# A change to a kernel

A Trainium2 kernel in raw Bass. Each change is traced through the code before it is run; then its result is given, and at the end why.

## The inputs

From the reference program:

~~~python
kernel_name = 'mk_gnn_ffn_d2_gnn_r16_3c8294'
~~~

The reference program's inputs, by name, type and shape:

~~~text
x: float32 [3125, 256]
src: int32 [53125]
dst: int32 [53125]
edge_type_3: int32 [53125]
edge_weight: float32 [53125]
L0_gnn_Win: float32 [256, 256]
L0_gnn_b_in: float32 [256]
L0_gnn_Wq: float32 [3, 256, 256]
L0_gnn_bq: float32 [3, 256]
L0_gnn_Wk: float32 [3, 256, 256]
L0_gnn_bk: float32 [3, 256]
L0_gnn_Wv: float32 [3, 256, 256]
L0_gnn_bv: float32 [3, 256]
L0_gnn_Eemb: float32 [3, 3, 256]
L0_gnn_Wo: float32 [3, 256, 256]
L0_gnn_bo: float32 [3, 256]
L0_gnn_ln_g: float32 [3, 256]
L0_gnn_ln_b: float32 [3, 256]
L0_gnn_W1: float32 [256, 256]
L0_gnn_b1: float32 [256]
L0_gnn_W2: float32 [256, 256]
L0_gnn_b2: float32 [256]
L0_ffn_router_w: float32 [32, 256]
L0_ffn_router_b: float32 [32]
L0_ffn_W1: float32 [32, 256, 64]
L0_ffn_b1: float32 [32, 64]
L0_ffn_W2: float32 [32, 64, 256]
L0_ffn_b2: float32 [32, 256]
L1_gnn_Ws: float32 [4, 256, 64]
L1_gnn_bs: float32 [4, 64]
L1_gnn_aw: float32 [4, 129]
L1_gnn_ab: float32 [4]
L1_ffn_Wr: float32 [256, 8]
L1_ffn_br: float32 [8]
L1_ffn_W1: float32 [8, 256, 512]
L1_ffn_b1: float32 [8, 512]
L1_ffn_W2: float32 [8, 512, 256]
L1_ffn_b2: float32 [8, 256]
L1_ffn_gamma: float32 [256]
L1_ffn_beta: float32 [256]
~~~

## The kernel

This version passes the check below. Parts that the changes do not touch are left out, as marked.

~~~python
from contextlib import ExitStack, contextmanager
import numpy as np
import concourse.bass as bass
from concourse import mybir
F32, BF16, I32 = mybir.dt.float32, mybir.dt.bfloat16, mybir.dt.int32
ALU = mybir.AluOpType
ACT = mybir.ActivationFunctionType
AX = mybir.AxisListType
P = 128
N, D, E = 3125, 256, 53125
H, DH, LAYERS = 4, 64, 3
NODE_TILES = -(-N // P)
# ... lines 13 to 24 left out
TILES = -(-E // MOST)
# ... lines 26 to 60 left out
def phase(nc, title, *names):
    sems = {}
    for name in names:
        name, _, many = name.partition("*")
        name, _, producer = name.partition("+")
        made = [nc.alloc_semaphore(f"{title}_{name}{i}") for i in range(int(many or 1))]
        sems[name] = made if many else made[0]
        if producer:
            engine = {"pe": nc.tensor, "act": nc.scalar, "dve": nc.vector, "pool": nc.gpsimd, "sp": nc.sync}[producer]
            for sem in made:
                engine.sem_inc(sem, FREE)
# ... lines 72 to 94 left out
def build(nc, t, out):
# ... lines 96 to 114 left out
    with ctx:
        def sb(name, shape, dt=F32, stack=ctx):
            return stack.enter_context(nc.sbuf_tensor(name, list(shape), dt))
        def pb(stack, name, shape, dt=F32):
            return stack.enter_context(nc.psum_tensor(name, list(shape), dt))
# ... lines 120 to 132 left out
        ones_b = sb("ones_b", (P, P), BF16)
# ... lines 134 to 170 left out
def edge_sort(nc, t, sb, pb, g):
    hid, ident, iota_w, valid, eps, kv = (g[k] for k in ("hid", "ident", "iota_w", "valid", "eps", "kv"))
    before_b, ones_b, xy_d, na_d, nb_d = (g[k] for k in ("before_b", "ones_b", "xy_d", "na_d", "nb_d"))
# ... lines 174 to 176 left out
    with ExitStack() as st:
# ... lines 178 to 183 left out
        before, ones, zeros = s("before", (P, P)), s("ones", (P, P)), s("zeros", (P, TILES))
# ... lines 185 to 194 left out
        with ExitStack() as own_st, phase(
                nc, "count", "loaded", "x_loaded", "const_ready", "filled", "zero_ready", "split", "parts", "hot*2",
# ... lines 197 to 217 left out
            def _(pool):
                pool.memset(ones_b[:, :], 1.0)
# ... lines 220 to 234 left out
            def _(v):
# ... lines 236 to 243 left out
                with v.Fori(0, EC // (2 * G16)) as i:
                    for j in range(2):
                        v.wait_ge(m.counted[j], i + FREE)
                        cols = bass.ds((i * 2 + j) * G16, G16)
                        v.tensor_tensor(hot_hi[:, j, :, :], bc(iota_b[:, 0:HI], 1, G16), bc(hi_b[:, cols], 2, HI), ALU.is_equal).then_inc(m.hot[j], 1)
                        v.tensor_tensor(hot_lo[:, j, :, :], bc(iota_b[:, :], 1, G16), bc(lo_b[:, cols], 2, LO), ALU.is_equal).then_inc(m.hot[j], 1)
# ... lines 250 to 252 left out
            def _(pe):
                pe.wait_ge(m.const_ready, 1)
                pe.matmul(hist[0:HI, 0:CHAINS * LO], zeros_b[:, 0:HI], zeros_b[:, :], start=True, stop=False)
                with pe.Fori(0, EC // (2 * G16)) as i:
                    for j in range(2):
                        pe.wait_ge(m.hot[j], i * 2 + 2)
# ... lines 259 to 264 left out
        with ExitStack() as own_st, phase(nc, "tables", "step", "row_sums", "carried", "most_ready", "spread", "node_ready", "stored",
# ... lines 266 to 287 left out
            def _(v):
# ... lines 289 to 305 left out
                v.sem_inc(m.row_sums, 1)
# ... lines 307 to 324 left out
                v.sem_inc(m.most_ready, 1)
# ... lines 326 to 350 left out
                v.sem_inc(m.node_ready, 1)
# ... lines 352 to 375 left out
        with ExitStack() as ps_st, phase(
                nc, "place", "const_ready", "hot*2", "turned", "hotT_ready", "same_ready", "masked", "counted", "place_ready", "high_ready",
# ... lines 378 to 436 left out
            def _(v):
                def hot(i, j, turns, old=False):
                    cols = bass.ds(i * CHAINS, CHAINS)
                    v.tensor_tensor(hot_hi[:, j, :, :], bc(iota_b[:, 0:HI], 1, CHAINS), bc(hi_b[:, cols], 2, HI), ALU.is_equal).then_inc(m.hot[j], 1)
                    if old:
                        v.wait_ge(m.picked, i - 1)
                    v.tensor_tensor(hot_lo[:, j, :, :], bc(iota_b[:, :], 1, CHAINS), bc(lo_b[:, cols], 2, LO), ALU.is_equal).then_inc(m.hot[j], 1)
                    v.wait_ge(m.hot[j], turns * 3 + 2)
                    v.tensor_tensor(hot_kind[:, j, :, :, :], bc(hot_lo[:, j, :, :], 2, 2), bc(kind[:, cols, :], 3, LO),
                                    ALU.mult).then_inc(m.hot[j], 1)
# ... lines 447 to 456 left out
                def turn(it, j):
# ... lines 458 to 461 left out
                    hot(i + 1, 1 - j, it + j, old)
# ... lines 463 to 471 left out
                hot(0, 0, 0)
# ... lines 473 to 489 left out
            def _(pe):
# ... lines 491 to 494 left out
                def turn(it, j):
# ... lines 496 to 516 left out
                    pe.wait_ge(m.hot[1 - j], (it + j) * 3 + 3)
# ... lines 518 to 520 left out
                pe.wait_ge(m.hot[0], 3)
# ... lines 522 to 527 left out
            def _(pool):
                last_row = pool.to_reg(XY - 1)
                with pool.Fori(0, TURNS // 2) as it:
                    for j in range(2):
                        pool.wait_ge(m.packed[j], it * 3 + 3)
                        pool.sem_inc(m.turn, 1)
# ... lines 534 to 539 left out
        with ExitStack() as own_st, phase(nc, "cut", "step", "hot_ready", "light_ready", "below_ready", "heavies_ready", "shift_ready", "shifted",
# ... lines 541 to 543 left out
            hot = own("hot_tile", (P, 4, TILES), BF16)
# ... lines 545 to 562 left out
            def _(pe):
                for u in range(NODE_TILES):
                    pe.wait_ge(m.hot_ready, u + 1)
                    pe.matmul(light_ps[:, 0:TILES], ones_b[:, :], hot[:, u % 4, :], start=u == 0, stop=u == NODE_TILES - 1).then_inc(m.light_ready, 1)
                for u in range(NODE_TILES):
                    pe.wait_ge(m.below_ready, u + 1)
                    pe.matmul(heavy_ps[:, 0:TILES], ones_b[:, :], hot[:, u % 4, :], start=u == 0, stop=u == NODE_TILES - 1).then_inc(m.heavies_ready, 1)
# ... lines 570 to 598 left out
            def _(v):
# ... lines 600 to 604 left out
                for u in range(NODE_TILES):
                    if u >= 4:
                        v.wait_ge(m.light_ready, u - 3)
                    v.tensor_scalar(hot[:, u % 4, :], iota[:, :], node_a[:, u, 1:2], node_a[:, u, 2:3], ALU.is_equal, ALU.mult).then_inc(m.hot_ready, 1)
# ... lines 609 to 615 left out
                v.sem_inc(m.shift_ready, 1)
                for u in range(NODE_TILES):
                    if u >= 4:
                        v.wait_ge(m.heavies_ready, u - 3)
                    v.tensor_scalar(hot[:, u % 4, :], done_h[:, :], node_a[:, u, 3:4], None, ALU.is_ge).then_inc(m.below_ready, 1)
                    if u == 3:
# ... lines 622 to 624 left out
                        v.sem_inc(m.row_done, 1)
                        then(v.tensor_copy(moved[0:GT, 0:GROUPS], row_i[0:GT, 0, :]))
                        then(v.tensor_single_scalar(row_i[0:GT, 1, :], moved[0:GT, 0:GROUPS], 1.0, ALU.add))
                        v.sem_inc(m.row_done, 1)
# ... lines 629 to 648 left out
                v.sem_inc(m.rows_ready, 1)
# ... lines 650 to 653 left out
                v.sem_inc(m.used, 1)
# ... lines 655 to 679 left out
def normalize(v, c, src, dst, stats, mv, std, rstd, eps, m, meanwhile=None):
# ... lines 681 to 684 left out
    v.sem_inc(m.turn, 1)
# ... lines 686 to 701 left out
def hidden_in(nc, t, sb, pb, g):
    x, ident, eps, x_d, perm_d, node_pos = g["hid"], g["ident"], g["eps"], g["x_d"], g["perm_d"], g["node_pos"]
    rows = g["kv"][:, :, :, :].rearrange("p a b c -> p (a b c)")[:, 0:NODE_TILES * HROW].rearrange("p (u c) -> p u c", c=HROW)
    with ExitStack() as st:
# ... lines 706 to 711 left out
        with phase(nc, "hid", "loaded", "turn", "ln_step", "std_ready", "banks_ready", "copied", "prod_ready", "stored+dve",
                   "x_added", "x_stored", "ends_loaded", "scattered") as (block, m):
# ... lines 714 to 725 left out
            def _(v):
# ... lines 727 to 738 left out
                with v.Fori(0, CHUNKS - 1) as c:
# ... lines 740 to 743 left out
                    v.sem_inc(m.turn, 1)
# ... lines 745 to 748 left out
            def _(pool):
                last_row = pool.to_reg(NP_ - 1)
                for c in range(CHUNKS):
# ... lines 752 to 756 left out
                    for u in range(CT):
                        if u % 2 == 0:
                            pool.wait_ge(m.stored, c * 3 + (u // 2 + 1 + FREE))
                        pool.indirect_dma_start(perm_d, bass.IndirectOffsetOnAxis(ap=node_pos[:, c * CT + u:c * CT + u + 1], axis=0),
                                                rows[:, c * CT + u, :], None, bounds_check=last_row,
                                                oob_is_err=False).then_inc(m.scattered, 16)
                pool.memset(g["totals"][:, :, :], 0.0)
                pool.wait_ge(m.scattered, NODE_TILES * 16)
# ... lines 765 to 931 left out
def attention_edges(nc, t, sb, pb, g):
# ... lines 933 to 935 left out
    with ExitStack() as st:
# ... lines 937 to 953 left out
        with phase(nc, "ae", "idx_ready", "turn", f"kv_loaded*{SETS}", "q_ready", "sel_ready", "kT_ready", "kT_copied",
# ... lines 955 to 957 left out
            def _(pool):
                last_row = pool.to_reg(NP_ - 1)
                def step(b, n, k):
                    pool.wait_ge(m.idx_ready, b - SETS + 2 if after(b, SETS) else 1)
                    pool.sem_inc(m.turn, 1)
# ... lines 963 to 968 left out
            def _(act):
# ... lines 970 to 974 left out
                def select(b, k):
                    if after(b, FEW):
                        act.wait_ge(m.weights_ready, (b - FEW) * 2 + 2)
                        act.sem_inc(m.turn, 1)
# ... lines 979 to 987 left out
                def destinations(b, k):
                    if after(b, 2) and (not isinstance(b, int) or b + SETS - 2 < BATCHES):
                        act.wait_ge(m.sums_ready, b - 1)
                        act.sem_inc(m.turn, 1)
# ... lines 992 to 1121 left out
def node_update(nc, t, sb, pb, g, layer):
    hid, eps, totals, types_d = g["hid"], g["eps"], g["totals"], g["types_d"]
    with ExitStack() as st:
# ... lines 1125 to 1132 left out
        with phase(nc, "nu", "wo_loaded", "bo_loaded", "ln_loaded", "ew_ready", "ew_done", "types_loaded", "hid_back", "used", "added+dve", "turn",
# ... lines 1134 to 1166 left out
            def _(v):
# ... lines 1168 to 1172 left out
                with v.Fori(0, CHUNKS) as c:
# ... lines 1174 to 1180 left out
                    v.sem_inc(m.turn, 1)
# ... lines 1182 to 1188 left out
            def _(act):
                def finish(c):
                    deviations(act, c, mv, std, eps, m)
                    act.wait_ge(m.shifted, c + 1)
                    act.sem_inc(m.turn, 1)
# ... lines 1194 to 1196 left out
def adjustment(nc, t, sb, pb, g):
    x, hid, ident, x_d, y_d, pos_node = (g[k] for k in ("x", "hid", "ident", "x_d", "y_d", "pos_node"))
    moved = g["kv"][:, :, :, :].rearrange("p a b c -> p (a b c)")[:, 0:NODE_TILES * D].rearrange("p (u d) -> p u d", d=D)
    with ExitStack() as st:
# ... lines 1201 to 1205 left out
        with phase(nc, "ad", "loaded", "x_loaded", "banks_ready", "copied+act", "u_ready", "relu_ready+act", "prod_ready+pe",
                   "biased+dve", "scattered*2", "moved_loaded*5") as (block, m):
            @block.sync
            def _(sp):
# ... lines 1210 to 1212 left out
                for j in range(2):
                    sp.wait_ge(m.scattered[j], (CHUNKS + 1 - j) // 2 * CT * 16)
# ... lines 1215 to 1218 left out
            def _(pool):
                last_row = pool.to_reg(NP_ - 1)
                for c in range(CHUNKS):
                    for u in range(CT):
                        if u % 2 == 0:
                            pool.wait_ge(m.biased, c * 3 + (u // 2 + 1 + FREE))
                        pool.indirect_dma_start(y_d, bass.IndirectOffsetOnAxis(ap=pos_node[:, c * CT + u:c * CT + u + 1], axis=0),
                                                y[:, c % 2, u, :], None, bounds_check=last_row, oob_is_err=False).then_inc(m.scattered[c % 2], 16)
# ... lines 1227 to 1241 left out
            def _(v):
                v.wait_ge(m.loaded, 64)
                v.wait_ge(m.x_loaded, 16)
                for c in range(CHUNKS):
                    if c >= 2:
                        v.wait_ge(m.scattered[c % 2], c // 2 * CT * 16)
# ... lines 1248 to 1272 left out
                    pe.wait_ge(m.relu_ready, c * 4 + (4 + FREE))
                    pe.wait_ge(m.biased, c * 3 + FREE)
                    for u in range(CT):
                        for k in range(2):
                            last = pe.matmul(prod[:, u // 2, (u % 2) * D:(u % 2 + 1) * D], u1T[:, k, u * P:(u + 1) * P],
                                             a2w[:, k, :], start=k == 0, stop=k == 1)
                        if u % 2 or u == CT - 1:
                            last.then_inc(m.prod_ready, 1)
                transposes(0)
                pe.wait_ge(m.loaded, 64)
                for c in range(CHUNKS):
                    chunk(c, c + 1 < CHUNKS)
def expert_logits(nc, t, sb, pb, g):
    x, hid, ident, eps, expert = (g[k] for k in ("x", "hid", "ident", "eps", "expert"))
    with ExitStack() as st:
        def s(name, shape, dt=F32):
            return sb("el_" + name, shape, dt, st)
        rw, rb = s("rw", (P, 2, EX0)), s("rb", (P, EX0))
        stats, mv, std, rstd = ln_buffers(s)
        xnT = s("xnT", (P, 2, CN))
        banks, lg_ps = pb(st, "el_banks", (P, 3, 512)), pb(st, "el_lg", (P, 512))
        with phase(nc, "el", "loaded", "turn", "ln_step", "std_ready", "banks_ready", "copied", "logits_ready",
                   "biased") as (block, m):
            @block.sync
            def _(sp):
                sp.dma_start(rw[:, :, :], t["router_w"]).then_inc(m.loaded, 16)
                sp.dma_start(rb[:, :], t["router_b"]).then_inc(m.loaded, 16)
            @block.vector
            def _(v):
                def norm(c):
                    if c:
                        v.wait_ge(m.ln_step, c * 4)
                    normalize(v, c, lambda u: x[:, c * CT + u, :], hid[:, c * CT:(c + 1) * CT, :], stats, mv, std, rstd, eps, m)
                def logits(c):
                    v.wait_ge(m.logits_ready, c + 1)
                    v.tensor_tensor(expert[:, c * CT:(c + 1) * CT, :], lg_ps[:, 0:CT * EX0].rearrange("p (u e) -> p u e", u=CT),
                                    bc(rb[:, :], 1, CT), ALU.add).then_inc(m.biased, 1)
                norm(0)
                v.wait_ge(m.loaded, 32)
                for c in range(CHUNKS):
                    if c + 1 < CHUNKS:
                        norm(c + 1)
                    logits(c)
            @block.scalar
            def _(act):
                deviations(act, 0, mv, std, eps, m)
                for c in range(CHUNKS):
                    if c:
                        act.wait_ge(m.logits_ready, c)
                    copy_transposed(act, c, banks, xnT, m.banks_ready, m.copied)
                    if c + 1 < CHUNKS:
                        deviations(act, c + 1, mv, std, eps, m)
            @block.tensor
            def _(pe):
                pe.wait_ge(m.loaded, 32)
                for c in range(CHUNKS):
                    pe.wait_ge(m.ln_step, c * 4 + 4)
                    if c:
                        pe.wait_ge(m.copied, c * 3)
                    transposed(pe, hid[:, c * CT:(c + 1) * CT, :], banks, ident, m.banks_ready)
                    if c:
                        pe.wait_ge(m.biased, c)
                    for u in range(CT):
                        pe.wait_ge(m.copied, c * 3 + (u // 2 + 1))
                        for k in range(2):
                            last = pe.matmul(lg_ps[:, u * EX0:(u + 1) * EX0], xnT[:, k, u * P:(u + 1) * P], rw[:, k, :],
                                             start=k == 0, stop=k == 1)
                    last.then_inc(m.logits_ready, 1)
def expert_sort(nc, t, sb, pb, g):
    hid, expert, slot, before_b, ones_b, xs_d, xt_d = (g[k] for k in ("hid", "expert", "slot", "before_b", "ones_b", "xs_d", "xt_d"))
    U = NODE_TILES
    SPLIT = (slice(0, 13), slice(13, U))
    with ExitStack() as st:
        def s(name, shape, dt=F32):
            return sb("es_" + name, shape, dt, st)
        iota, tcol = s("iota", (P, EX0)), s("tcol", (P, 1))
        best, first = s("best", (P, U)), s("first", (P, U))
        eq, hot = s("eq", (P, U, EX0)), s("hot", (P, U, EX0), BF16)
        given = s("given", (P, U + 1, EX0))
        tiles, t_end, s_base = s("tiles", (P, EX0)), s("t_end", (P, EX0)), s("s_base", (P, EX0))
# ... lines 1353 to 1360 stand in the diff
                sp.dma_start(tcol[:, :], t["c_tcol"]).then_inc(m.loaded, 16)
                sp.wait_ge(m.table_ready, 1)
                sp.dma_start(xt_d.unsqueeze(1), own_i[:, :]).then_inc(m.table_stored, 16)
                sp.wait_ge(m.table_stored, 16)
                sp.dma_start(g["tile_expert"][0:1, :], xt_d.unsqueeze(0)).then_inc(m.table_loaded, 16)
                sp.wait_ge(m.table_loaded, 16)
            @block.tensor
            def _(pe):
                pe.wait_ge(m.hot_ready, 1)
                for b, us in enumerate(SPLIT):
                    rows = hot[:, us, :].rearrange("p u e -> p (u e)")
# ... lines 1372 to 1377 stand in the diff
                def then(ins):
                    done[0] += 1
                    ins.then_inc(m.step, 1)
                    v.wait_ge(m.step, done[0])
                v.wait_ge(m.loaded, 32)
                then(v.tensor_single_scalar(iota[:, :], iota[:, :], -float(EX0), ALU.add))
                then(v.tensor_reduce(best[:, :], expert[:, :, :], axis=AX.X, op=ALU.max))
                then(v.tensor_tensor(eq[:, :, :], expert[:, :, :], bc(best[:, :], 2, EX0), ALU.is_equal))
                then(v.tensor_tensor(expert[:, :, :], eq[:, :, :], bc(iota[:, :], 1, U), ALU.mult))
                then(v.tensor_reduce(first[:, :], expert[:, :, :], axis=AX.X, op=ALU.min))
                v.tensor_tensor(hot[:, :, :], bc(first[:, :], 2, EX0), bc(iota[:, :], 1, U), ALU.is_equal).then_inc(m.hot_ready, 1)
                then(v.memset(given[:, 0, :], 0.0))
                then(v.memset(zeros[:, :], 0.0))
                v.wait_ge(m.counted, 4)
                for u in range(U):
                    b = u // 13
                    cols = slice((u - b * 13) * EX0, (u - b * 13 + 1) * EX0)
                    then(v.tensor_tensor(given[:, u + 1, :], given[:, u, :], total[:, b, cols], ALU.add))
                then(v.tensor_single_scalar(tiles[:, :], given[:, U, :], float(P - 1), ALU.add))
                then(v.tensor_copy(tiles_i[:, :], tiles[:, :]))
                then(v.tensor_single_scalar(tiles_i[:, :], tiles_i[:, :], 7, ALU.logical_shift_right))
                then(v.tensor_copy(tiles[:, :], tiles_i[:, :]))
                then(v.tensor_tensor_scan(t_end[:, :], tiles[:, :], zeros[:, :], 0.0, ALU.add, ALU.add))
                then(v.tensor_tensor(ended[:, :], t_end[:, :], bc(tcol[:, 0], 1, EX0), ALU.is_le))
                then(v.tensor_reduce(own[:, :], ended[:, :], axis=AX.X, op=ALU.add))
                v.tensor_single_scalar(own_i[:, :], own[:, :], float(EX0 - 1), ALU.min).then_inc(m.table_ready, 1)
                then(v.tensor_tensor(s_base[:, :], t_end[:, :], tiles[:, :], ALU.subtract))
                then(v.tensor_single_scalar(s_base[:, :], s_base[:, :], float(P), ALU.mult))
                then(v.tensor_tensor(eq[:, :, :], given[:, 0:U, :], bc(s_base[:, :], 1, U), ALU.add))
                for b, us in enumerate(SPLIT):
                    n = us.stop - us.start
                    then(v.tensor_tensor(expert[:, us, :], eq[:, us, :], ahead[:, b, 0:n * EX0].rearrange("p (u e) -> p u e", e=EX0), ALU.add))
                then(v.tensor_tensor(eq[:, :, :], expert[:, :, :], hot[:, :, :], ALU.mult))
                then(v.tensor_reduce(first[:, :], eq[:, :, :], axis=AX.X, op=ALU.add))
                v.tensor_copy(slot[:, :], first[:, :]).then_inc(m.slot_ready, 1)
            @block.gpsimd
            def _(pool):
                pool.wait_ge(m.slot_ready, 1)
# ... lines 1416 to 1421 stand in the diff
    with ExitStack() as st:
        def s(name, shape, dt=F32):
            return sb("et_" + name, shape, dt, st)
        w = s("w", (P, XSETS, XW))
        xs, xT = s("xs", (P, XSETS, D)), s("xT", (P, 2, 2, P))
        hs = s("hs", (H0 + 1, 2, P))
        o = s("o", (P, XSETS, D))
        xT_ps, h_ps, o_ps = pb(st, "et_xTp", (P, 2, 512)), pb(st, "et_hp", (P, 2, 512)), pb(st, "et_op", (P, 2, 512))
        with phase(nc, "et", f"w_loaded*{XSETS}", f"x_loaded*{XSETS}", "ones_ready", "xT_ready", "xT_copied", "h_ready", "relu_ready",
                   "o_ready", "o_done", "turn", f"stored*{XSETS}") as (block, m):
            @block.sync
            def _(sp):
                experts = []
                def step(b, n, k):
                    if k == 0:
                        experts[:] = nc.values_load_multi_w_load_instructions(
                            tile_expert[0:1, bass.ds(b, XSETS)], engines=(mybir.EngineType.SP,), min_val=0, max_val=EX0 - 1,
                            skip_runtime_bounds_check_because="the table is clamped to the experts where it is made")[1]
                    if after(b, XSETS):
                        sp.wait_ge(m.o_ready, b - XSETS + 1)
                    sp.dma_start(xs[:, k, :], xs_d[bass.ds(b * P, P), :]).then_inc(m.x_loaded[k], 16)
                    sp.dma_start(w[:, k, :], t["EW"][bass.ds(experts[k], 1)].rearrange("a p c -> p (a c)")).then_inc(m.w_loaded[k], 16)
                batches(sp, 0, XTILES, XSETS, step, XSETS)
            @block.scalar
            def _(act):
                def copy(b, k):
                    act.wait_ge(m.xT_ready, b + 1)
                    if after(b, 2):
                        act.wait_ge(m.h_ready, b - 1)
                    act.activation(xT[:, k % 2, :, :], xT_ps[:, k % 2, 0:D].rearrange("p (k n) -> p k n", n=P), ACT.Copy).then_inc(m.xT_copied, 1)
                def step(b, n, k):
                    if not isinstance(b, int) or b + 1 < XTILES:
                        copy(b + 1, k + 1)
                    act.wait_ge(m.h_ready, b + 1)
                    if after(b, 2):
                        act.wait_ge(m.o_ready, b - 1)
                    act.activation(hs[0:H0, k % 2, :], h_ps[0:H0, k % 2, 0:P], ACT.Relu, bias=w[0:H0, k, XW - 1:XW]).then_inc(m.relu_ready, 1)
                copy(0, 0)
                batches(act, 0, XTILES - 1, XSETS, step, XSETS)
                step(XTILES - 1, None, (XTILES - 1) % XSETS)
            @block.gpsimd
            def _(pool):
                def step(b, n, k):
                    pool.wait_ge(m.o_done, b + 1)
                    pool.sem_inc(m.turn, 1)
                    pool.dma_start(xo_d[bass.ds(b * P, P), :], o[:, k, :]).then_inc(m.stored[k], 16)
                batches(pool, 0, XTILES, XSETS, step, XSETS)
                for k in range(XSETS):
                    pool.wait_ge(m.stored[k], XTILES // XSETS * 16)
            @block.vector
            def _(v):
                v.memset(hs[H0:H0 + 1, :, :], 1.0).then_inc(m.ones_ready, 1)
                def step(b, n, k):
                    v.wait_ge(m.o_ready, b + 1)
                    if after(b, XSETS):
                        v.wait_ge(m.stored[k], n * 16)
                    v.tensor_single_scalar(o[:, k, :], o_ps[:, k % 2, 0:D], 0.0, ALU.max).then_inc(m.o_done, 1)
                batches(v, 0, XTILES, XSETS, step, XSETS)
            @block.tensor
            def _(pe):
                def transposes(b, n, k):
                    pe.wait_ge(m.x_loaded[k], n * 16 + 16)
                    if after(b, 2):
                        pe.wait_ge(m.xT_copied, b - 1)
                    for i in range(2):
                        last = pe.transpose(xT_ps[:, k % 2, i * P:(i + 1) * P], xs[:, k, i * P:(i + 1) * P], ident[:, :])
                    last.then_inc(m.xT_ready, 1)
                def hidden(b, n, k):
                    pe.wait_ge(m.w_loaded[k], n * 16 + 16)
                    pe.wait_ge(m.xT_copied, b + 1)
                    if after(b, 2):
                        pe.wait_ge(m.relu_ready, b - 1)
                    for i in range(2):
                        last = pe.matmul(h_ps[0:H0, k % 2, 0:P], w[:, k, i * H0:(i + 1) * H0], xT[:, k % 2, i, :], start=i == 0, stop=i == 1)
                    last.then_inc(m.h_ready, 1)
                def outs(b, k):
                    pe.wait_ge(m.relu_ready, b + 1)
                    if after(b, 2):
                        pe.wait_ge(m.o_done, b - 1)
                    pe.matmul(o_ps[:, k % 2, 0:D], hs[:, k % 2, :], w[0:H0 + 1, k, 2 * H0:2 * H0 + D], start=True, stop=True).then_inc(m.o_ready, 1)
# ... lines 1502 to 1529 left out
def features(nc, t, sb, pb, g):
    x, ident, eps, f_d, as_d, node_pos = (g[k] for k in ("x", "ident", "eps", "f_d", "as_d", "node_pos"))
    with ExitStack() as st:
# ... lines 1533 to 1542 left out
        with phase(nc, "fe", "loaded", "turn", "ln_step", "std_ready", "banks_ready", "copied", "prod_ready", "biased+dve", "weighted",
                   "wa_ready", "dots_ready", "rows_ready+dve", "rows_stored+sp", "scattered") as (block, m):
# ... lines 1545 to 1554 left out
            def _(pool):
                last_row = pool.to_reg(NP_ - 1)
                pool.memset(g["totals"][:, :, :], 0.0)
                for u in range(NODE_TILES):
                    if u % CT == 0:
                        pool.wait_ge(m.rows_ready, u // CT * 2 + (2 + FREE))
                    pool.indirect_dma_start(as_d, bass.IndirectOffsetOnAxis(ap=node_pos[:, u:u + 1], axis=0), a_src[:, u, :], None,
                                            bounds_check=last_row, oob_is_err=False).then_inc(m.scattered, 16)
                pool.wait_ge(m.scattered, NODE_TILES * 16)
            @block.vector
            def _(v):
# ... lines 1566 to 1593 left out
                with v.Fori(0, CHUNKS - 1) as c:
                    v.wait_ge(m.banks_ready, c * 3 + 3)
                    v.sem_inc(m.turn, 1)
# ... lines 1597 to 1628 left out
def source_scores(nc, t, sb, pb, g):
    as_d, parts_d, a_placed = g["as_d"], g["parts_d"], g["a_placed"]
    COLS = NP_ * H // P
    with ExitStack() as st:
        whole, parts = sb("ss_whole", (P, 2, COLS), F32, st), sb("ss_parts", (P, 3, COLS), BF16, st)
        with phase(nc, "ss", "loaded", "step", "stored", "placed") as (block, m):
# ... lines 1635 to 1644 left out
            def _(v):
# ... lines 1646 to 1652 left out
                v.sem_inc(m.step, 1)
def pooling_edges(nc, t, sb, pb, g):
# ... lines 1655 to 1657 left out
    with ExitStack() as st:
# ... lines 1659 to 1672 left out
        with phase(nc, "pe", "loaded", "const_ready", "turn", "idx_ready", f"feat_loaded*{SETS}", "src_ready", "edge_step",
# ... lines 1674 to 1676 left out
            def _(pool):
                last_row = pool.to_reg(NP_ - 1)
                def step(b, n, k):
                    pool.wait_ge(m.idx_ready, b - SETS + 2 if after(b, SETS) else 1)
                    pool.sem_inc(m.turn, 1)
# ... lines 1682 to 1691 left out
            def _(act):
                def select(b, k):
                    if after(b, FEW):
                        act.wait_ge(m.weights_ready, b - FEW + 1)
                        act.sem_inc(m.turn, 1)
# ... lines 1697 to 1706 left out
                def destinations(b, k):
                    if after(b, 2) and (not isinstance(b, int) or b + SETS - 2 < BATCHES):
                        act.wait_ge(m.sums_ready, b - 1)
                        act.sem_inc(m.turn, 1)
# ... lines 1711 to 1810 left out
def pooled_nodes(nc, t, sb, pb, g):
# ... lines 1812 to 1814 left out
    with ExitStack() as st:
# ... lines 1816 to 1821 left out
        with phase(nc, "pn", "rows_ready", "row_step", "banks_ready", "divided", "scattered", f"moved_loaded*{CHUNKS}", "turn", "added", "ln_step",
                   "std_ready", "cols_ready") as (block, m):
            @block.sync
            def _(sp):
                sp.wait_ge(m.scattered, NODE_TILES * 16)
# ... lines 1827 to 1830 left out
            def _(pool):
                last_row = pool.to_reg(NP_ - 1)
                for u in range(NODE_TILES):
                    pool.wait_ge(m.divided, u + 1)
                    pool.indirect_dma_start(p_d, bass.IndirectOffsetOnAxis(ap=pos_node[:, u:u + 1], axis=0), hid[:, u, :], None,
                                            bounds_check=last_row, oob_is_err=False).then_inc(m.scattered, 16)
# ... lines 1837 to 1895 left out
def routed_ffn(nc, t, sb, pb, g, out):
    x, hid, ident, eps, node_sum = (g[k] for k in ("x", "hid", "ident", "eps", "node_sum"))
    with ExitStack() as st:
# ... lines 1899 to 2001 left out
        with phase(nc, "rf", "loaded", "hb_ready", "turn", "banks_ready", "copied+act", "h_ready", "gelu_ready+act", "prod_ready",
# ... lines 2003 to 2012 left out
            def _(pool):
                with pool.Fori(0, CHUNKS) as c:
                    pool.wait_ge(m.copied, c * 3 + FREE)
                    pool.sem_inc(m.turn, 1)
# ... lines 2017 to 2160 left out
~~~

## The check

Each version is built for the chip and then run in the instruction-level simulator with its race detector on. The run must end, and the outputs must be finite and agree with the reference within bounds. A version can fail by a data race, a semaphore race, a deadlock, NaN or inf, wrong values, a read of memory that it has not written, or a refusal by the build. The simulator fills memory that was never written with NaN and refuses most reads of bytes that still belong to an earlier tile. The race detector takes semaphore waits and drains, with what follows from them, as order. Queue order serves between TensorE's matmuls and transposes, except in the row-tile case below; on another engine it does not order a compute instruction's write after an earlier compute instruction's read, whatever the distance. It also counts as data races, when nothing orders them, two engines on one PSUM bank and 32-partition quadrant, reads included; two matmuls from different row tiles of one tiling mode into one bank and quadrant; and two Pool instructions in which different Q7 cores both read or both write the same 16 partitions, the cores being counted from each operand's start partition. A wait on an engine's compute instruction covers its earlier compute instructions. Most reads of SBUF or PSUM bytes last written under another tensor's name are refused, padding included.

## Change 1, to the kernel above

~~~diff
--- before.py
+++ after.py
@@ -1353,8 +1353,10 @@
         tiles_i, zeros = s("tiles_i", (P, EX0), I32), s("zeros", (P, EX0))
         ended, own, own_i = s("ended", (P, EX0)), s("own", (P, 1)), s("own_i", (P, 1), I32)
         ahead, total = pb(st, "es_ahead", (P, 2, 512)), pb(st, "es_total", (P, 2, 512))
+        spare = pb(st, "es_spare", (P, 512))
+        BUSY = 48
         with phase(nc, "es", "loaded", "hot_ready", "counted", "step", "slot_ready", "table_ready", "table_stored", "table_loaded",
-                   "scattered") as (block, m):
+                   "scattered", "most_issued") as (block, m):
             @block.sync
             def _(sp):
                 sp.dma_start(iota[:, :], t["c_iota_e"]).then_inc(m.loaded, 16)
@@ -1372,6 +1374,9 @@
                     n = (us.stop - us.start) * EX0
                     pe.matmul(ahead[:, b, 0:n], before_b[:, :], rows, start=True, stop=True).then_inc(m.counted, 1)
                     pe.matmul(total[:, b, 0:n], ones_b[:, :], rows, start=True, stop=True).then_inc(m.counted, 1)
+                pe.wait_ge(m.most_issued, 1)
+                for _ in range(BUSY):
+                    pe.matmul(spare[:, :], ones_b[:, :], hot[:, 0:16, :].rearrange("p u e -> p (u e)"), start=True, stop=True)
             @block.vector
             def _(v):
                 done = [0]
@@ -1416,6 +1421,8 @@
                 for u in range(U):
                     pool.indirect_dma_start(xs_d, bass.IndirectOffsetOnAxis(ap=slot[:, u:u + 1], axis=0), hid[:, u, :], None,
                                             bounds_check=XTILES * P - 1, oob_is_err=False).then_inc(m.scattered, 16)
+                    if u == 15:
+                        pool.sem_inc(m.most_issued, 1)
                 pool.wait_ge(m.scattered, 16 * U)
 def expert_tiles(nc, t, sb, pb, g):
     ident, tile_expert, xs_d, xo_d = (g[k] for k in ("ident", "tile_expert", "xs_d", "xo_d"))
~~~

### Trace

1. The hunks in order.
 - Hunk 1: a new PSUM tensor `es_spare` (P, 512) in F32, a constant `BUSY = 48`, and a new semaphore name `most_issued` in phase "es".
 - Hunk 2: TensorE, after its four counting matmuls, waits `most_issued` ≥ 1 and issues 48 matmuls into `spare` from `ones_b` and `hot[:, 0:16, :]`.
 - Hunk 3: Pool does `sem_inc(m.most_issued, 1)` after its scatter u == 15.

2. PSUM space. `spare` takes 512 × 4 = 2048 bytes per partition, exactly one bank. `ahead` and `total` are (P, 2, 512), two banks each, so the phase holds five of eight. Is any bank held outside? `expert_tiles` takes 2 + 2 + 2 = 6 from the same `pb` on its own stack, so at most two can be held permanently, and 5 + 2 = 7 fits. All shapes are whole banks, so `spare` shares none with `ahead` or `total`.

3. Operand shapes. `spare[:, :]` has 512 columns; the moving operand has 16·EX0. The definition of EX0 is left out. With `NODE_TILES` = ceil(3125/128) = 25, the code splits at 13 and places 13·EX0 columns in a 512-wide row, so EX0 ≤ 39. A split is only needed if 25·EX0 > 512, so EX0 is at least 21 if the split has that purpose. EX0 = 32 lies in that range and gives 16·32 = 512 exactly; another value would mismatch. The printed lines point to 32 without stating it, so a small risk stays.

4. Legality. Both operands are bf16 in SBUF, output is fp32 in PSUM, K = 128, M = 128, N = 512. The Trainium skill's PSUM page limits one matmul output to one bank of 512 fp32, which is met. The slice of `hot` is contiguous, u-major, and uses the same rearrange as `rows`.

5. Who writes the inputs? `ones_b` is set by `pool.memset(ones_b[:, :], 1.0)` in "count" and is already used by the `total` matmuls. `hot` is written whole by the `tensor_tensor(...).then_inc(m.hot_ready, 1)`, and TensorE waits `hot_ready` ≥ 1 first. Does anything rewrite `hot` during the 48 reads? VectorE later only reads it in `tensor_tensor(eq, expert, hot, mult)`. Here, between TensorE and VectorE, reads against reads in SBUF are no race.

6. Writes to `spare`: trip 0, trip 24 and trip 47 all overwrite the same bank with start=True, stop=True. They are full-array matmuls, one row tile, so TensorE queue order serves. No engine reads `spare`, so its values cannot reach an output.

7. Could the wait hang? Chain: VectorE signals `hot_ready`; TensorE issues four matmuls, `counted` reaches 4, all before its new wait; VectorE passes `wait_ge(m.counted, 4)` and eventually signals `slot_ready`; Pool issues u = 0..15, then increments `most_issued` to 1; TensorE goes on. Pool needs nothing from the 48 matmuls, so there is no cycle.

8. Semaphore. `most_issued` has one increment of 1 and one wait for 1, so no second increment can meet it. The name carries neither "+" nor "*", so `phase` makes one semaphore with no initial FREE. Is the increment a false completion signal? It comes after DMA issue, not landing, but the matmuls use no scattered data; completion is still guarded by `pool.wait_ge(m.scattered, 16 * U)` = 400.

9. End of phase. The 48 matmuls signal nothing. Can their reads of `hot` or writes to `spare` overlap `et` tensors on the same addresses? The exit code of `phase` is left out. Printed evidence: in "el", the last `logits` writes `expert` with `.then_inc(m.biased, 1)`, no instruction waits for that last count, and "es" reads `expert` on VectorE waiting only on its own `loaded`. The Trainium skill's VectorE page says a same-engine read after write is not safe by queue order, so the phase boundary must order completed work on VectorE. A boundary that does so for VectorE presumably covers TensorE as well; the printed lines do not show it.

10. Weighing. Values are untouched, the chain is acyclic, and banks fit. The riskiest access is the tail of unsignalled matmuls reading `hot` into the phase end, resting on the boundary inferred in step 9; the second is 16·EX0 = 512. The forecast is that the version passes.

Verdict before the run: it passes the check (chance of passing: 88 in 100).

### Result

The version passed the check. It also gave the right result on a Trainium2 chip.

## Why change 1 passed

A near version failed with a semaphore race:

~~~text
SemaphoreRace: PE (I-6171) waits for semaphore $108 es_scattered0 >= 256, which can be met by Pool (I-6323) (incremented it to 16), Pool (I-6326) (incremented it to 32), Pool (I-6329) (incremented it to 48), Pool (I-6332) (incremented it to 64), Pool (I-6335) (incremented it to 80), Pool (I-6338) (incremented it to 96), Pool (I-6341) (incremented it to 112), Pool (I-6344) (incremented it to 128), Pool (I-6347) (incremented it to 144), Pool (I-6350) (incremented it to 160), Pool (I-6353) (incremented it to 176), Pool (I-6356) (incremented it to 192), Pool (I-6359) (incremented it to 208), Pool (I-6362) (incremented it to 224), Pool (I-6365) (incremented it to 240), Pool (I-6368) (incremented  [cut]
~~~

From that version to this one:

~~~diff
--- before.py
+++ after.py
@@ -1357,5 +1357,5 @@
         BUSY = 48
         with phase(nc, "es", "loaded", "hot_ready", "counted", "step", "slot_ready", "table_ready", "table_stored", "table_loaded",
-                   "scattered") as (block, m):
+                   "scattered", "most_issued") as (block, m):
             @block.sync
             def _(sp):
@@ -1375,5 +1375,5 @@
                     pe.matmul(ahead[:, b, 0:n], before_b[:, :], rows, start=True, stop=True).then_inc(m.counted, 1)
                     pe.matmul(total[:, b, 0:n], ones_b[:, :], rows, start=True, stop=True).then_inc(m.counted, 1)
-                pe.wait_ge(m.scattered, 16 * 16)
+                pe.wait_ge(m.most_issued, 1)
                 for _ in range(BUSY):
                     pe.matmul(spare[:, :], ones_b[:, :], hot[:, 0:16, :].rearrange("p u e -> p (u e)"), start=True, stop=True)
@@ -1422,4 +1422,6 @@
                     pool.indirect_dma_start(xs_d, bass.IndirectOffsetOnAxis(ap=slot[:, u:u + 1], axis=0), hid[:, u, :], None,
                                             bounds_check=XTILES * P - 1, oob_is_err=False).then_inc(m.scattered, 16)
+                    if u == 15:
+                        pool.sem_inc(m.most_issued, 1)
                 pool.wait_ge(m.scattered, 16 * U)
 def expert_tiles(nc, t, sb, pb, g):
~~~

The riskiest place is the point where TensorE learns how far Pool's scatter has got. The near version used `pe.wait_ge(m.scattered, 16 * 16)`. There `scattered` collects 16 from each of the U = 25 indirect DMAs, 400 in all, and nothing holds back the later ones. The message lists many Pool increments that can meet the wait for 256, so reaching 256 does not say which transfers completed. The Trainium skill's DMA page states the same rule: transfers finish independently, and in-flight DMAs sharing one semaphore can fill each other's count.

This version waits on `most_issued`. Its single `pool.sem_inc(m.most_issued, 1)` stands after the issue at `u == 15`, so only one increment can meet the wait for 1. That shows issue and not landing, which suffices, because the matmuls read `ones_b` and `hot` and none of the scattered rows. The remaining wait on `scattered`, `16 * U`, needs every increment and so leaves no choice between them.

The added matmuls write only `spare`, a bank of its own that nobody reads. `hot` is complete before `hot_ready` and is only read afterwards. Pool does not wait on these matmuls, so no cycle arises.

The trace in hindsight. The forecast was right. Steps 7 and 8 decided it: an acyclic chain, and one increment for one wait, with completion left to the full count 25 × 16 = 400. Step 9 is false in one particular: before VectorE reads `expert` in "es" it waits not only on `loaded` but also, through `then`, on `step` ≥ 1 from the `iota` instruction, and a wait on an engine's compute instruction covers its earlier compute instructions, so that evidence does not show that the phase boundary orders completed work. Step 3 rested on the left-out value of EX0; the pass settles that the operand shapes were accepted, and 16 × 32 = 512 fits. Step 9 rested on the left-out exit of `phase`; the pass settles that the checker found no unordered overlap at the phase end. Step 2's bank total also rested on left-out allocations, and the build accepted it.

To carry over. When one engine must learn the progress of a stream of DMAs that share a semaphore, check that its wait counts every increment that is ordered neither after the wait nor after the increments that the wait counts; a partial count can be met by other transfers. A separate increment by the issuing engine, with no wait or drain before it that covers the DMAs, shows issue only, so check that the waiter uses none of the transferred data.
